# A change to a kernel

A Trainium2 kernel in raw Bass. Each change is traced through the code before it is run; then its result is given, and at the end why.

## The inputs

From the reference program:

~~~python
kernel_name = 'mk_xattn_seq_d2_seqx_r8_2d439c'
~~~

The reference program's inputs, by name, type and shape:

~~~text
x: float32 [8, 56, 256]
ctx_2048: float32 [8, 1500, 256]
mask_BxS2_bf1: bool [8, 1500]
L0_xattn_Wq: float32 [256, 256]
L0_xattn_Wk: float32 [256, 256]
L0_xattn_Wv: float32 [256, 256]
L0_xattn_Wo: float32 [256, 256]
L0_xattn_ln_gamma: float32 [256]
L0_xattn_ln_beta: float32 [256]
L0_xattn_gate: float32 [1]
L1_xattn_ln1_scale: float32 [256]
L1_xattn_ln1_offset: float32 [256]
L1_xattn_wq1: float32 [256, 2048]
L1_xattn_bq1: float32 [2048]
L1_xattn_wk1: float32 [256, 2048]
L1_xattn_bk1: float32 [2048]
L1_xattn_wv1: float32 [256, 2048]
L1_xattn_bv1: float32 [2048]
L1_xattn_wo1: float32 [2048, 256]
L1_xattn_bo1: float32 [256]
L1_xattn_bias_k1: float32 [1, 1, 16, 128]
L1_xattn_bias_v1: float32 [1, 1, 16, 128]
L1_xattn_ln2_scale: float32 [256]
L1_xattn_ln2_offset: float32 [256]
L1_xattn_wq2: float32 [256, 2048]
L1_xattn_bq2: float32 [2048]
L1_xattn_wk2: float32 [256, 2048]
L1_xattn_bk2: float32 [2048]
L1_xattn_wv2: float32 [256, 2048]
L1_xattn_bv2: float32 [2048]
L1_xattn_wo2: float32 [2048, 256]
L1_xattn_bo2: float32 [256]
L1_xattn_bias_k2: float32 [1, 1, 16, 128]
L1_xattn_bias_v2: float32 [1, 1, 16, 128]
L1_xattn_ln_mlp_scale: float32 [256]
L1_xattn_ln_mlp_offset: float32 [256]
L1_xattn_w_fc1: float32 [256, 1024]
L1_xattn_b_fc1: float32 [1024]
L1_xattn_w_fc2: float32 [1024, 256]
L1_xattn_b_fc2: float32 [256]
~~~

## The kernel

This version passes the check below. Parts that the changes do not touch are left out, as marked.

~~~python
from contextlib import ExitStack
import concourse.bass as bass
from concourse import mybir
F32 = mybir.dt.float32
F32R = mybir.dt.float32r
U8 = mybir.dt.uint8
ALU = mybir.AluOpType
ACT = mybir.ActivationFunctionType
AX = mybir.AxisListType
P = 128
B = 8
TQ = 56
D = 256
DH = D // P
S = 1500
H = 16
HD0 = D // H
K = 128
NQ = B * TQ
ROWS = H * TQ
TILES = ROWS // P
GT = B * TILES
CH = -(-S // P)
TAIL = S - (CH - 1) * P
SB = S // 3
GRP = CH // 3
F = 1024
EPS = 1e-5
QC = 2 * TQ
NS = 4
# ... lines 31 to 33 left out
def build(nc, io):
    with ExitStack() as ctx:
        def sb(name, shape, dt=F32):
            return ctx.enter_context(nc.sbuf_tensor(name, shape, dt))
        def sem(name):
            return ctx.enter_context(nc.semaphore(name))
        ps = ctx.enter_context(nc.psum_tensor("ps", [P, 8, 512], F32))
# ... lines 41 to 49 left out
        spare = sb("spare", [P, NS, 2 * P])
# ... lines 51 to 78 left out
                v = v.rearrange("p (a b) -> p a b", b=shape[1])
            if len(shape) == 3:
                v = v.rearrange("p (a b c) -> p a b c", b=shape[1], c=shape[2])
            return v
        prob = at(ar, 0, CH * P)
        mask_b = at(ar, 1536, S)
        rs_b = at(ar, 1536 + 1500, S)
        pt = at(rr, 0, 2, CH, P)
        qt = at(rr, 2 * CH * P, 6, DH, P)
        w0 = at(ar, 4536, 6, D)
        xc = at(ar, 0, DH, NQ)
        sq = at(ar, 896, DH, NQ)
        diag = at(ar, 1792, NQ // QC, QC)[0:QC]
        rs4 = at(ar, 2240, NQ // QC)[0:QC]
        ht = at(ar, 3136, DH, NQ)
        w_raw = at(ar, 4032, NS, 512)
        head_cols = spare[:, :, :].rearrange("p n (c k) -> p (n c) k", k=P)
        dk_raw = spare
        dk_prod = at(ar, 0, 2, P)
        g32 = at(ar, 0, 2, NQ)
        cx_flat = cx[:, :, :].rearrange("p c d -> p (c d)")
        w_s = at(cx_flat, 0, 2 * NS, 512)
        h1 = at(rr, 2048, 4, NQ)
        oh0 = at(cx_flat, 0, 2 * 3, DH * NQ)
        oh = at(rr, 3840, 2 * 2, DH * NQ)
        hs = at(rr, 3840, 2, DH, NQ)
        dv_m = at(rr, 3840 + 3584, 2, P)
        small = sb("small", [P, 2 * P + NQ])
        dv = small[0:80, 0:P]
        dv2 = small[0:80, P:2 * P]
        pb_f = small[0:80, 2 * P:2 * P + NQ]
        pb_s = sb("pb_s", [80, NQ], F32R)
# ... lines 111 to 117 stand in the diff
        cbv = sb("cbv", [H, 1])
        lb_s = sb("lb_s", [H, NQ])
        tiles_row = sb("tiles_row", [GT, P])
        NV = 0
        V = {}
        for n, w in (("g0", DH), ("b0", DH), ("s1", DH), ("o1", DH), ("s2", DH), ("o2", DH),
                     ("sm", DH), ("om", DH), ("bo1", DH), ("bo2", DH), ("bf2", DH), ("bf1", 8)):
            V[n] = vec[:, NV:NV + w]
            NV += w
        hb = sb("hb", [P, 4, H])
        gam_b = small[:, 0:D]
        names = """const_dma gate_dma seed fix ident_ready masks_ready gate_ready
            rawt_in raw_in stat_out stat_in mask_in mask_ready
            ct_hi ct_lo_v ct_lo_p cx_hi cx_lo_p cx_lo_v
            bn_done aggr_done std_ready stat_t stat_row at_p a_ready
            q_hi q_lo scores red neg_ready extra_exp exp_done sum_ready rinv_ready pb_ready
            tr p_hi p_lo pv o_low_ready o_ready o_t o_back
            w_in0 w_in1 w_in2 w_in3 w_hi w_lo dk_in0 dk_in1 dk_in2 dk_in3 dk_ready prod_ready u_ready
            oh_hi oh_lo dv_ready m1 h1_hi h1_lo gelu_done m2 qe_act qe_dve y_done x_ready
            ln_pe ln_dve ln_pow h_hi h_lo ht_ready h_split small_in small_dve small_pe small_dma phase out_done
            w0_in w0_even w0_hi w0_lo w0_mask w0_mean x_in fix_v""".split()
        s = {n: sem(n) for n in names}
        W0_M = 0
        W0_S = 1024
        QT0 = 3072
        X0 = QT0 + 4 * NQ
        M2_0 = H
        M1_0 = 2 + H
        assert X0 + 4 * NQ <= RR
        LN_V = 6
        STATS_AT = 1
        N_CONST = 17
        lb_d = io["lb_d"]
        pb_d = io["pb_d"]
        st_d = io["st_d"]
        block = ctx.enter_context(nc.Block())
        def f(v):
            return v.bitcast(F32)
# ... lines 156 to 159 left out
        def groups(eng, steps, group):
            last = steps // NS - 1
# ... lines 162 to 183 left out
        def _(sp):
            sp.dma_start(xt[:, :, :], io["xt"].rearrange("(e p) q -> p e q", p=P)).then_inc(s["x_in"], 16)
            sp.dma_start(w0[:, 0:2, :], io["wq0t"].rearrange("(e p) q -> p e q", p=P)).then_inc(s["w0_in"], 16)
            sp.dma_start(w0[:, 2:4, :], io["wk0"].rearrange("(e p) q -> p e q", p=P)).then_inc(s["w0_in"], 16)
            sp.dma_start(gam_b[:, :], io["g0row"].partition_broadcast(P)).then_inc(s["w0_in"], 16)
            def constants():
                n_const = 1
                for name, dst in (("g0", V["g0"]), ("b0", V["b0"]), ("s1", V["s1"]), ("o1", V["o1"]),
# ... lines 192 to 195 left out
                    sp.dma_start(dst, io[name]).then_inc(s["const_dma"], 16)
                    n_const += 1
                sp.dma_start(gate_t[:, 0:1], io["gate"].partition_broadcast(P)).then_inc(s["const_dma"], 16)
                assert n_const == N_CONST
            def load_context(r, b, nxt):
                bc = r * B + nxt
                src = io["ctx_t"][bass.ds(b, 1), :, :].rearrange("o (e p) t -> p (o e) t", p=P)
                body = io["ctx"][bass.ds(b, 1), 0:(CH - 1) * P, :].rearrange("o (c p) d -> p (o c) d", p=P)
                tail = io["ctx"][bass.ds(b, 1), (CH - 1) * P:S, :].rearrange("o p d -> p o d")
# ... lines 205 to 220 left out
            def load_mask(b):
                src = io["mask"][bass.ds(b, 1), :].rearrange("o t -> (o t)").partition_broadcast(P)
# ... lines 223 to 232 left out
            sp.dma_start(w0[:, 0:2, :], io["wv0t"].rearrange("(e p) q -> p e q", p=P)).then_inc(s["w0_in"], 16)
            sp.dma_start(w0[:, 2:4, :], io["wo0t"].rearrange("(e p) q -> p e q", p=P)).then_inc(s["w0_in"], 16)
            with sp.Fori(0, B - 1) as b:
                load_mask(b + 1)
                load_context(0, b + 1, b + 1)
                token_stats(b + 1)
            def step_weights(kind, i, n, base, slot, fresh):
                first, second = W1[(kind, i)]
                w0 = io[first].rearrange("(e p) k -> p e k", p=P)[:, :, bass.ds(n * P, P)]
                w1 = io[second][bass.ds(n * P, P), :]
                if kind == "a":
                    rows = [io[f"{name}{i}"].rearrange("h k -> (h k)")[bass.ds(n * P, P)].partition_broadcast(P)
                            for name in ("biask", "bk")]
                if not fresh:
                    wait_apart(sp, s["w_hi"], base + n - NS + 1)
                    wait_apart(sp, s["w_lo"], base + n - NS + 1)
                if not fresh and kind == "a" or kind == "o":
                    wait_apart(sp, s["prod_ready"], A_BASE[i] // 2 + (n - NS + 1 if kind == "a" else H))
                sp.dma_start(w_raw[:, slot, 0:D].rearrange("p (e k) -> p e k", e=DH), w0)\
                    .then_inc(s[f"w_in{slot}"], 16)
                sp.dma_start(w_raw[:, slot, D:2 * D], w1).then_inc(s[f"w_in{slot}"], 16)
                if kind == "a":
                    for c in (0, 1):
                        sp.dma_start(dk_raw[:, slot, c * P:(c + 1) * P], rows[c]).then_inc(s[f"dk_in{slot}"], 16)
            def first_weights(kind, i, base):
                for n in range(NS):
                    step_weights(kind, i, n, base, n, base == 0)
            def weights(kind, i, steps, base):
                if kind != "o":
                    first_weights(kind, i, base)
                with sp.Fori(1, steps // NS) as m:
                    for slot in range(NS):
                        step_weights(kind, i, NS * m + slot, base, slot, False)
            load_context(1, 0, 0)
            sp.wait_ge(s["w0_lo"], 4)
            for i in (1, 2):
# ... lines 269 to 293 stand in the diff
            sp.wait_ge(s["x_ready"], 8)
            sp.dma_start(io["out"].rearrange("(e p) q -> p e q", p=P), xt[:, :, :]).then_inc(s["out_done"], 16)
            sp.wait_ge(s["out_done"], 16)
        @block.gpsimd
        def _(pool):
            pool.memset(raw[:, CH - 1, :], 0.0).then_inc(s["seed"], 1)
            for t, v in ((ident[:, :], 0.0), (head_rows[:, :, 0], 1.0), (head_cols[:, :, :], 0.0),
                         (mean_w[:, :], 1.0 / D), (mhalf[:, :], -0.5), (o_row[:, :], 0.0), (mv[:, :, :], 1.0)):
                pool.memset(t, v).then_inc(s["fix"], 1)
            pool.wait_ge(s["fix"], 7)
            pool.affine_select(out=ident[:, :], in_=ident[:, :], compare_op=ALU.not_equal, fill=1.0,
                               base=0, pattern=[[-1, P]], channel_multiplier=1).then_inc(s["ident_ready"], 1)
            pool.affine_select(out=head_rows[:, :, 0], in_=head_rows[:, :, 0], compare_op=ALU.is_ge, fill=0.0,
                               base=0, pattern=[[-HD0, HPC]], channel_multiplier=1).then_inc(s["fix"], 1)
            pool.wait_ge(s["fix"], 8)
            pool.affine_select(out=head_rows[:, :, 0], in_=head_rows[:, :, 0], compare_op=ALU.is_ge, fill=0.0,
                               base=HD0 - 1, pattern=[[HD0, HPC]], channel_multiplier=-1).then_inc(s["fix"], 1)
            for m in range(HPC):
                pool.memset(head_cols[:, m, m * HD0:(m + 1) * HD0], 1.0).then_inc(s["fix"], 1)
            drain(pool, 1)
            def low0(n, src):
                pool.wait_ge(s["w0_hi"], n + 1)
                v = at(rr, W0_S, 4, 2 * D)[:, 2 * (n % 2):2 * (n % 2) + 2, :]
                pool.tensor_tensor(v[:, :, D:2 * D], src, f(v[:, :, 0:D]), ALU.subtract).then_inc(s["w0_lo"], 1)
            def norm_context(b):
                wait_apart(pool, s["aggr_done"], b + 1)
                pool.tensor_scalar(mv[:, 1, :], mv[:, 1, :], EPS, None, ALU.add).then_inc(s["std_ready"], 1)
                pool.wait_ge(s["std_ready"], 2 * b + 1)
                pool.tensor_tensor(mv[:, 1, :], mv[:, 1, :], mhalf[:, :], ALU.pow).then_inc(s["std_ready"], 1)
                pool.wait_ge(s["stat_in"], 16 * (b + 1))
                pool.wait_ge(s["rawt_in"], 16 * (b + 1))
                for e in range(DH):
                    pool.tensor_tensor(raw_t[:, e, :], raw_t[:, e, :], rs_b, ALU.mult).then_inc(s["at_p"], 1)
# ... lines 327 to 330 left out
            def split_ct(r, b):
# ... lines 332 to 334 left out
                pool.tensor_tensor(ct[:, 1, :, v], raw_t[:, :, v], f(ct[:, 0, :, v]), ALU.subtract)\
                    .then_inc(s["ct_lo_p"], 1)
            def split_cx(r, b):
                bc = r * B + b
                for k in (0, 2):
                    v = slice(GRP * k, GRP * (k + 1))
                    pool.wait_ge(s["cx_hi"], 3 * bc + k + 1)
                    pool.tensor_tensor(cx[:, v, D:2 * D], raw[:, v, :], f(cx[:, v, 0:D]), ALU.subtract)\
# ... lines 343 to 360 left out
            def step_splits(kind, i, steps, base):
                def step(n, m, slot):
                    pool.wait_ge(s["w_hi"], base + n + 1)
                    pool.tensor_tensor(w_s[:, 2 * slot + 1, :], w_raw[:, slot, :], f(w_s[:, 2 * slot, :]),
                                       ALU.subtract).then_inc(s["w_lo"], 1)
                    if kind == "a":
                        pool.wait_ge(s[f"dk_in{slot}"], 32 * (A_BASE[i] // 2 // NS + m + 1))
                        pool.tensor_tensor(dk_raw[:, slot, 0:P], dk_raw[:, slot, 0:P], dk_raw[:, slot, P:2 * P],
                                           ALU.subtract).then_inc(s["dk_ready"], 1)
                for n in range(NS - 1):
# ... lines 371 to 376 left out
                step(NS - 1, 0, NS - 1)
                if kind == "a":
                    whole_h(i - 1, V[f"o{i}"])
                with pool.Fori(1, steps // NS) as m:
                    for slot in range(NS):
                        step(NS * m + slot, m, slot)
# ... lines 383 to 386 left out
            for jc in (0, 1):
                for n in range(HPC):
                    if 8 * jc + n >= 2:
                        pool.wait_ge(s["m1"], M1_0 - 16 + 8 * jc + n - 1)
# ... lines 391 to 405 left out
        def three(eng, out, w_hi, w_lo, x_hi, x_lo, start, stop):
            eng.matmul(out, w_hi, x_hi, start=start, stop=False, skip_group_check=True)
            eng.matmul(out, w_hi, x_lo, start=False, stop=False, skip_group_check=True)
            return eng.matmul(out, w_lo, x_hi, start=False, stop=stop, skip_group_check=True)
        @block.tensor
        def _(pe):
# ... lines 412 to 422 left out
            for jc in range(2):
                for e in range(DH):
                    mm = three(pe, ps[:, jc, 0:NQ], wq[:, e, P * jc:P * jc + P], wq[:, e, D + P * jc:D + P * jc + P],
                               xs[:, 0, e * NQ:(e + 1) * NQ], xs[:, 1, e * NQ:(e + 1) * NQ], e == 0, e == DH - 1)
                mm.then_inc(s["m1"], 1)
            for h in range(H):
# ... lines 429 to 436 left out
                for e in range(DH):
                    mm = three(pe, ps[:, 2 + 2 * (h % 2) + e, 0:NQ], wm[:, e * P:e * P + P],
                               wm[:, D + e * P:D + e * P + P], q_s[:, 0, jc * NQ:(jc + 1) * NQ],
                               q_s[:, 1, jc * NQ:(jc + 1) * NQ], True, True)
                mm.then_inc(s["m2"], 1)
# ... lines 442 to 444 left out
            def scores(r, b, t, g, j):
# ... lines 446 to 461 left out
                for e in range(DH):
                    mm = three(pe, ps[:, j, 0:SB], qt[:, 2 * q, e, :], qt[:, 2 * q + 1, e, :],
                               ct[:, 0, e, v], ct[:, 1, e, v], e == 0, e == DH - 1)
                mm.then_inc(s["scores"], 1)
            def transposes(r, g, k):
# ... lines 467 to 469 left out
                for c in range(GRP * k, GRP * (k + 1)):
                    mm = pe.transpose(ps[:, 3 + k, (c % GRP) * P:(c % GRP) * P + P], prob[:, c * P:(c + 1) * P],
                                      ident[:, :])
                mm.then_inc(s["tr"], 1)
            def turn_output(r, g):
# ... lines 475 to 477 left out
                for e in range(DH):
                    mm = pe.transpose(ps[:, 7, e * P:(e + 1) * P], o_row[:, e * P:(e + 1) * P], ident[:, :])
                mm.then_inc(s["o_t"], 1)
            def weighted(r, b, t, g):
                gg, bc = r * GT + g, r * B + b
                pe.wait_ge(s["o_ready"], r * (GT + 1) + g + 1)
                for c in range(CH):
                    n = P if c < CH - 1 else TAIL
                    if c % GRP == 0:
                        pe.wait_ge(s["p_hi"], 3 * gg + c // GRP + 1)
                        pe.wait_ge(s["p_lo"], 3 * gg + c // GRP + 1)
                        if t == 0:
                            pe.wait_ge(s["cx_hi"], 3 * bc + c // GRP + 1)
                            if c // GRP == 1:
                                pe.wait_ge(s["cx_lo_v"], bc + 1)
                            else:
                                pe.wait_ge(s["cx_lo_p"], 2 * bc + 1 + c // GRP // 2)
                    pe.matmul(ps[:, 6, :], pt[0:n, 0, c, :], cx[0:n, c, :], start=c == 0, stop=False,
                              skip_group_check=True)
                    mm = pe.matmul(ps[:, 6, 0:D], pt[0:n, 1, c, :], cx[0:n, c, 0:D], start=False,
                                   stop=c == CH - 1, skip_group_check=True)
                mm.then_inc(s["pv"], 1)
            def batch(r, b, last):
                for t in range(TILES):
                    g = TILES * b + t
                    nb, nt = (b, t + 1) if t < TILES - 1 else (b + 1, 0)
                    for k in range(3):
                        if not (last and t == TILES - 1):
                            scores(r, nb, nt, g + 1, k)
                        transposes(r, g, k)
                    if r == 0 and t == 3 and not last:
                        turn_stats(b + 1, r * (GT + 1) + g)
                    turn_output(r, g - 1)
                    weighted(r, b, t, g)
            def run(r):
                if r:
                    pe.wait_ge(s["u_ready"], H * r)
                    pe.wait_ge(s["ht_ready"], DH * r)
                    for e in range(DH):
                        mm = pe.matmul(ps[0:H, 3, 0:NQ], u_k[:, e, :], ht[:, e, :], start=e == 0, stop=e == DH - 1)
                    mm.then_inc(s["small_pe"], 1)
# ... lines 519 to 525 stand in the diff
                batch(r, B - 1, True)
                turn_output(r, GT - 1)
            run(0)
            drain(pe, 3)
            pe.wait_ge(s["w0_even"], 4)
            for e in range(DH):
                pe.matmul(ps[:, 4, 0:D], mean_w[:, :], w0[:, 4 + e, :], start=e == 0, stop=e == DH - 1)
            for jc in (0, 1):
                for e in range(DH):
                    mm = pe.matmul(ps[:, 5, jc:jc + 1], w0[:, e, P * jc:P * jc + P], V["b0"][:, e:e + 1],
                                   start=e == 0, stop=e == DH - 1)
            mm.then_inc(s["w0_mean"], 1)
            for h in range(H):
                jc = h // HPC
                wm = at(rr, W0_M + 512 * (h % 2), 4, P)
                ohs = oh0[:, 2 * (h % 3):2 * (h % 3) + 2, :]
                pe.wait_ge(s["w0_mask"], H + h + 1)
                pe.wait_ge(s["oh_hi"], h + 1)
                pe.wait_ge(s["oh_lo"], h + 1)
                for e in range(DH):
                    mm = three(pe, ps[:, jc, 0:NQ], wm[:, 2 * e, :], wm[:, 2 * e + 1, :],
                               ohs[:, 0, e * NQ:(e + 1) * NQ], ohs[:, 1, e * NQ:(e + 1) * NQ],
                               h % HPC == 0 and e == 0, h % HPC == HPC - 1 and e == DH - 1)
                mm.then_inc(s["m1"], 1)
            pe.wait_ge(s["h1_lo"], 4)
            pe.wait_ge(s["w0_lo"], 4)
            wo = at(rr, W0_S + 1024, 2, 2 * D)
            o_s = at(rr, QT0, 2, 2 * NQ)
            for e in range(DH):
                for jc in (0, 1):
                    mm = three(pe, ps[:, 2 + e, 0:NQ], wo[:, jc, e * P:e * P + P], wo[:, jc, D + e * P:D + e * P + P],
                               o_s[:, 0, jc * NQ:(jc + 1) * NQ], o_s[:, 1, jc * NQ:(jc + 1) * NQ], jc == 0, jc == 1)
            mm.then_inc(s["y_done"], 1)
            drain(pe, 4)
            def norm(n):
                for e in range(DH):
                    mm = pe.matmul(ps[:, 0, 0:NQ], mean_w[:, :], xt[:, e, :], start=e == 0, stop=e == DH - 1)
                mm.then_inc(s["ln_pe"], 1)
                pe.wait_ge(s["ln_dve"], LN_V * n + 2)
                for c in range(NQ // QC):
                    for e in range(DH):
                        mm = pe.matmul(ps[0:QC, 1, c:c + 1], sq[:, e, QC * c:QC * (c + 1)], mean_w[:, 0:1],
                                       start=e == 0, stop=e == DH - 1)
                mm.then_inc(s["ln_pe"], 1)
                pe.wait_ge(s["ln_dve"], LN_V * n + 4)
                pe.matmul(ps[:, 2, 0:NQ], mean_w[0:QC, :], diag.rearrange("p c q -> p (c q)"), start=True, stop=True)\
                    .then_inc(s["ln_pe"], 1)
                pe.wait_ge(s["h_lo"], DH * (n + 1))
            def first_product(kind, base, n, slot, fresh):
                pe.wait_ge(s["w_lo"], base + n + 1)
                if not fresh:
                    pe.wait_ge(s["h1_lo"], 4 + base + n - 1)
                w = w_s[:, 2 * slot:2 * slot + 2, 0:D]
                slot %= 2
                out = ps[:, slot, 0:NQ]
                if kind == "o":
                    i = O_BASE_I[base]
                    pe.wait_ge(s["oh_hi"], H * i + n + 1)
                    pe.wait_ge(s["oh_lo"], H * i + n + 1)
                    x = oh[:, 2 * slot:2 * slot + 2, :]
                else:
                    x = hs[:, :, :, :].rearrange("p s e q -> p s (e q)")
                for e in range(DH):
# ... lines 589 to 598 stand in the diff
                slot %= 2
                if kind == "a" and not fresh:
                    pe.wait_ge(s["qe_act"], H * i + n - 1)
                    pe.wait_ge(s["qe_dve"], H * i + n - 1)
                for e in range(DH):
                    out = ps[:, 2 + 2 * slot + e, 0:NQ] if kind == "a" else ps[:, 6 + e, 0:NQ]
                    mm = three(pe, out, w[:, 0, e * P:e * P + P], w[:, 1, e * P:e * P + P], h1[:, 2 * slot, :],
                               h1[:, 2 * slot + 1, :], kind == "a" or first, kind == "a" or last)
                mm.then_inc(s["m2"], 1)
            def products(kind, i, steps, base):
                def group(m, first, last):
                    for slot in range(NS):
# ... lines 611 to 619 stand in the diff
                products("a", i, H, A_BASE[i])
                drain(pe, 3 * i + 2)
# ... lines 622 to 629 stand in the diff
            products("m", 0, F // P, M_BASE)
            drain(pe, 11)
        @block.scalar
        def _(act):
            drain(act, 1)
            act.wait_ge(s["x_in"], 16)
            act.activation(at(rr, X0, 2, DH * NQ)[:, 0, :], xt[:, :, :].rearrange("p e q -> p (e q)"), ACT.Copy)\
                .then_inc(s["h_split"], 1)
            def high0(n, src):
                v = at(rr, W0_S, 4, 2 * D)[:, 2 * (n % 2):2 * (n % 2) + 2, 0:D]
                act.activation(v, src, ACT.Copy).then_inc(s["w0_hi"], 1)
            act.wait_ge(s["w0_in"], 48)
            high0(0, w0[:, 0:2, :])
            act.wait_ge(s["w0_even"], 3)
            high0(1, w0[:, 2:4, :])
            for jc in (0, 1):
                act.wait_ge(s["m1"], jc + 1)
                act.activation(at(rr, QT0, 4, NQ)[:, jc, :], ps[:, jc, 0:NQ], ACT.Copy, scale=SCALE0)\
                    .then_inc(s["h1_hi"], 1)
            def q_back(h, bank, scale, done):
                dst = qo_head(h)[:, 0, :, :]
                wait_apart(act, s["m2"], done)
                act.activation(dst, ps[:, bank, 0:NQ].rearrange("p (b q) -> p b q", b=B), ACT.Copy, scale=scale)\
                    .then_inc(s["qe_act"], 1)
            def turn_stats(b):
                act.wait_ge(s["stat_t"], b + 1)
                act.wait_ge(s["stat_out"], 16 * b)
                act.activation(mv_row[:, :], ps[0:CH, 7, 256:256 + P], ACT.Copy).then_inc(s["stat_row"], 1)
            for h in range(H):
                q_back(h, 2 + 2 * (h % 2), 1.0, h + 1)
                if h == STATS_AT:
                    turn_stats(0)
# ... lines 662 to 750 left out
            def split_heads(i, n, slot, fresh):
                dst = (oh if i else oh0)[:, 2 * slot, :]
                src = qo_head(n)
                if not fresh:
                    wait_apart(act, s["m1"], M1_0 + O_BASE[i] + n - 1 if i else 2 + n - 2)
# ... lines 756 to 765 left out
            for jc in (0, 1):
                act.wait_ge(s["m1"], 2 + HPC * (jc + 1))
# ... lines 768 to 775 left out
            def first_split(kind, i, base, n, slot, fresh):
                src = ps[:, slot, 0:NQ]
                if kind == "m":
# ... lines 779 to 781 left out
                    wait_apart(act, s["m1"], M1_0 + base + n + 1)
                    act.activation(g32[:, slot, :], src, ACT.Gelu, bias=col)\
                        .then_inc(s["h1_hi"], 1)
                else:
# ... lines 786 to 788 left out
                    wait_apart(act, s["m1"], M1_0 + base + n + 1)
                    act.activation(h1[:, 2 * slot, :], src, ACT.Identity, bias=col).then_inc(s["h1_hi"], 1)
            def products(kind, i, steps, base):
                def high_weights(n, m, slot):
                    act.wait_ge(s[f"w_in{slot}"], 32 * (base // NS + m + 1))
                    if not isinstance(n, int) or n >= NS:
                        act.wait_ge(s["m2"], M2_0 + base + n - NS + 1)
                    act.activation(w_s[:, 2 * slot, :], w_raw[:, slot, :], ACT.Copy).then_inc(s["w_hi"], 1)
                def group(m, first, last):
                    for slot in range(NS):
                        n = NS * m + slot
                        if kind == "o" and not (last and slot >= NS - 2):
                            split_heads(i, n + 2, slot % 2, False)
                        if not (last and slot == NS - 1):
                            first_split(kind, i, base, n + 1, (slot + 1) % 2, first and slot == 0)
                        if not (last and slot):
                            high_weights(n + NS - 1, m + (1 if slot else 0), (slot + NS - 1) % NS)
                        if kind == "a":
                            q_back(n, 2 + 2 * (slot % 2), SCALE, M2_0 + base + n + 1)
                for n in range(NS - 1):
# ... lines 809 to 829 left out
        def _(dve):
            drain(dve, 1)
            for p0 in (0, 32, 64):
                dve.tensor_copy(hsel[p0:p0 + 32, :], ident[p0:p0 + 32, p0:p0 + H])
# ... lines 834 to 844 left out
            dve.tensor_tensor(x_s[:, 1, :], xt[:, :, :].rearrange("p e q -> p (e q)"), f(x_s[:, 0, :]), ALU.subtract)\
# ... lines 846 to 853 left out
            for jc in (0, 1):
                dve.wait_ge(s["h1_hi"], jc + 1)
                dve.scalar_tensor_tensor(out=q_s[:, 2 + jc, :], in0=ps[:, jc, 0:NQ], scalar=SCALE0,
                                         in1=f(q_s[:, jc, :]), op0=ALU.mult, op1=ALU.subtract)\
# ... lines 858 to 890 left out
            def split_ct(r, b):
                bc = r * B + b
                for j in (0, 2):
                    v = slice(SB * j, SB * (j + 1))
                    dve.wait_ge(s["ct_hi"], 3 * bc + j + 1)
                    dve.tensor_tensor(ct[:, 1, :, v], raw_t[:, :, v], f(ct[:, 0, :, v]), ALU.subtract)\
                        .then_inc(s["ct_lo_v"], 1)
            def split_cx(r, b):
                v = slice(GRP, 2 * GRP)
                dve.wait_ge(s["cx_hi"], 3 * (r * B + b) + 2)
                dve.tensor_tensor(cx[:, v, D:2 * D], raw[:, v, :], f(cx[:, v, 0:D]), ALU.subtract)\
                    .then_inc(s["cx_lo_v"], 1)
            def split_q(r, t, g):
# ... lines 904 to 906 left out
                dve.tensor_tensor(qt[:, 2 * q + 1, :, :], qo_tile(g), f(qt[:, 2 * q, :, :]), ALU.subtract)\
# ... lines 908 to 944 left out
            def low_probs(r, g, k):
# ... lines 946 to 948 left out
                dve.tensor_tensor(pt[:, 1, v, :], ps[:, 3 + k, :].rearrange("p (c q) -> p c q", q=P),
                                  f(pt[:, 0, v, :]), ALU.subtract).then_inc(s["p_lo"], 1)
# ... lines 951 to 964 left out
                        split_q(r, (t + 2) % TILES, g + 2)
                    if r == 0 and not last:
                        if t == 1:
                            load_stats(b + 1, 0, 5)
                        if t == 2:
                            load_stats(b + 1, 5, CH)
                    if t == 5 and not last:
                        split_ct(r, b + 1)
                    dve.wait_ge(s["o_low_ready"], gg + 1)
                    dve.wait_ge(s["rinv_ready"], gg + 1)
                    dve.wait_ge(s["o_t"], r * (GT + 1) + g + 1)
                    dve.scalar_tensor_tensor(out=o_row[:, :], in0=ps[:, 6, 0:D], scalar=rinv[:, :], in1=o_low[:, :],
                                             op0=ALU.mult, op1=ALU.add).then_inc(s["o_ready"], 1)
                    if not end:
                        sums(r, g + 1)
                    if r == 0 and not last and t >= 4:
                        scale_tokens(b + 1, t - 4)
                    if t == TILES - 1 and not last:
                        split_cx(r, b + 1)
            def run(r):
                dve.memset(prob[:, S:CH * P], 0.0)
                dve.memset(o_row[:, :], 0.0).then_inc(s["o_ready"], 1)
                split_q(r, 0, 0)
                split_q(r, 1, 1)
                if r == 0:
                    split_ct(r, 0)
                    mask_bias(0)
                    for k in range(3):
                        scale_tokens(0, k)
                split_cx(r, 0)
                for k in range(3):
                    row_max(r, 0, k)
# ... lines 997 to 1003 stand in the diff
                    batch(r, b, False)
                batch(r, B - 1, True)
            def split_heads(i, n, slot):
                dve.wait_ge(s["oh_hi"], H * i + n + 1)
                v = (oh if i else oh0)[:, 2 * slot:2 * slot + 2, :]
                v = v.rearrange("p s (e b q) -> p s e b q", e=DH, b=B)
                for e in range(DH):
                    ins = dve.tensor_tensor(v[:, 1, e, :, :], qo_head(n)[:, e, :, :], f(v[:, 0, e, :, :]), ALU.subtract)
                ins.then_inc(s["oh_lo"], 1)
            run(0)
            drain(dve, 3)
            dve.wait_ge(s["w0_in"], 80)
            for e in range(DH):
                ins = dve.tensor_scalar(w0[:, 4 + e, :], w0[:, e, :], V["g0"][:, e:e + 1], None, ALU.mult)
            ins.then_inc(s["w0_even"], 1)
            dve.wait_ge(s["w0_mean"], 1)
            dve.tensor_copy(bias0[:, :], ps[:, 5, 0:2])
            dve.tensor_tensor(w0[:, 4:6, :], w0[:, 4:6, :], ps[:, 4:5, 0:D].to_broadcast([P, DH, D]), ALU.subtract)\
                .then_inc(s["w0_even"], 1)
            for h in range(H):
                split_heads(0, h, h % 3)
            for jc in (0, 1):
                dve.wait_ge(s["h1_hi"], 2 + jc + 1)
                dve.scalar_tensor_tensor(out=q_s[:, 2 + jc, :], in0=ps[:, jc, 0:NQ], scalar=bias0[:, jc:jc + 1],
                                         in1=f(q_s[:, jc, :]), op0=ALU.add, op1=ALU.subtract).then_inc(s["h1_lo"], 1)
            dve.wait_ge(s["y_done"], 1)
            for e in range(DH):
                dve.scalar_tensor_tensor(out=xt[:, e, :], in0=ps[:, 2 + e, 0:NQ], scalar=gate_t[:, 1:2],
                                         in1=xt[:, e, :], op0=ALU.mult, op1=ALU.add).then_inc(s["x_ready"], 1)
            drain(dve, 4)
            def norm(n, scale, offset):
                k = LN_V * n
                dve.wait_ge(s["ln_pe"], 3 * n + 1)
                dve.tensor_tensor(xc, xt[:, :, :], ps[:, 0:1, 0:NQ].to_broadcast([P, DH, NQ]), ALU.subtract)\
# ... lines 1038 to 1054 left out
                for e in range(DH):
                    dve.wait_ge(s["h_hi"], DH * n + e + 1)
                    dve.scalar_tensor_tensor(out=hs[:, 1, e, :], in0=ht[:, e, :], scalar=offset[:, e:e + 1],
                                             in1=f(hs[:, 0, e, :]), op0=ALU.add, op1=ALU.subtract)\
                        .then_inc(s["h_lo"], 1)
            def first_split(kind, i, base, n, slot, fresh):
                dve.wait_ge(s["h1_hi"], 4 + base + n + 1)
                if kind == "m":
# ... lines 1063 to 1066 left out
                    dve.tensor_tensor(h1[:, 2 * slot + 1, :], g32[:, slot, :], f(h1[:, 2 * slot, :]), ALU.subtract)\
                        .then_inc(s["h1_lo"], 1)
                else:
                    col = hb[:, 2 * (i - 1) + (kind == "o"), bass.ds(n, 1)]
                    dve.scalar_tensor_tensor(out=h1[:, 2 * slot + 1, :], in0=ps[:, slot, 0:NQ], scalar=col,
                                             in1=f(h1[:, 2 * slot, :]), op0=ALU.add, op1=ALU.subtract)\
                        .then_inc(s["h1_lo"], 1)
            def extra_key(i, n, slot):
                j = A_BASE[i] // 2 + n
                dve.wait_ge(s["dk_ready"], j + 1)
                if not isinstance(j, int) or j:
                    dve.wait_ge(s["u_ready"], j)
                dve.tensor_tensor(dk_prod, w_raw[:, slot, 0:D].rearrange("p (e k) -> p e k", e=DH),
                                  dk_raw[:, slot:slot + 1, 0:P].to_broadcast([P, DH, P]), ALU.mult).then_inc(s["prod_ready"], 1)
                dve.wait_ge(s["prod_ready"], j + 1)
                dve.tensor_reduce(u_k[:, :, bass.ds(n, 1)], dk_prod, AX.X, ALU.add).then_inc(s["u_ready"], 1)
            def extra_value(i, n, slot, fresh):
                if not fresh:
                    dve.wait_ge(s["m1"], M1_0 + O_BASE[i] + n - 1)
                dve.tensor_scalar(dv_m[0:80, slot, :], dvr[:, :], hsel[0:80, bass.ds(n, 1)], None, ALU.mult)\
                    .then_inc(s["dv_ready"], 1)
            def products(kind, i, steps, base):
                def group(m, first, last):
                    for slot in range(NS):
                        n = NS * m + slot
                        if kind == "o" and not (last and slot >= NS - 2):
                            split_heads(i, n + 2, slot % 2)
                            extra_value(i, n + 2, slot % 2, False)
                        if not (last and slot == NS - 1):
                            if kind == "a":
                                extra_key(i, n + 1, (slot + 1) % NS)
                            first_split(kind, i, base, n + 1, (slot + 1) % 2, first and slot == 0)
                        if kind == "a":
                            dve.wait_ge(s["m2"], M2_0 + base + n + 1)
                            q_back(n, 3 + 2 * (slot % 2), SCALE)
                if kind == "o":
# ... lines 1103 to 1108 stand in the diff
                first_split(kind, i, base, 0, 0, True)
                groups(dve, steps, group)
            def add_output(bias, base, steps):
                dve.wait_ge(s["m2"], M2_0 + base + steps)
                for e in range(DH):
                    dve.scalar_tensor_tensor(out=xt[:, e, :], in0=ps[:, 6 + e, 0:NQ], scalar=bias[:, e:e + 1],
                                             in1=xt[:, e, :], op0=ALU.add, op1=ALU.add).then_inc(s["x_ready"], 1)
# ... lines 1116 to 1122 stand in the diff
                dve.wait_ge(s["fix_v"], 9 * (i - 1) + 1)
                dve.tensor_tensor(cb[:, 3 * P:4 * P], cb[:, 3 * P:4 * P], cb[:, 0:P], ALU.mult).then_inc(s["fix_v"], 1)
                dve.wait_ge(s["fix_v"], 9 * (i - 1) + 2)
                dve.tensor_reduce(cbv[:, :], cb[:, 3 * P:4 * P], AX.X, ALU.add).then_inc(s["small_dve"], 1)
                drain(dve, 3 * i + 2)
                dve.wait_ge(s["small_dve"], sd + 1)
# ... lines 1129 to 1155 stand in the diff
            norm(2, V["sm"], V["om"])
            products("m", 0, F // P, M_BASE)
            add_output(V["bf2"], M_BASE, F // P)
            drain(dve, 11)
def kernel(**inputs):
    import numpy as np
    import concourse.bacc as bacc
    from concourse.bass_utils import run_bass_kernel_spmd
    x = {k: np.asarray(v) for k, v in inputs.items()}
    l0, l1 = "L0_xattn_", "L1_xattn_"
    def cols(a, n):
        return np.ascontiguousarray(a.reshape(n, -1).T)
    ctx = x["ctx_2048"]
    arrays = {
        "xt": np.ascontiguousarray(x["x"].reshape(NQ, D).T),
        "ctx": np.ascontiguousarray(ctx),
        "ctx_t": np.ascontiguousarray(ctx.transpose(0, 2, 1)),
        "mask": np.ascontiguousarray(x["mask_BxS2_bf1"]).view(np.uint8),
        "gate": x[l0 + "gate"].reshape(1),
        "wq0t": np.ascontiguousarray(x[l0 + "Wq"].T),
        "wk0": np.ascontiguousarray(x[l0 + "Wk"]),
        "wv0t": np.ascontiguousarray(x[l0 + "Wv"].T),
        "wo0t": np.ascontiguousarray(x[l0 + "Wo"].T),
        "g0row": x[l0 + "ln_gamma"],
        "g0": cols(x[l0 + "ln_gamma"], 2), "b0": cols(x[l0 + "ln_beta"], 2),
        "sm": cols(x[l1 + "ln_mlp_scale"], 2), "om": cols(x[l1 + "ln_mlp_offset"], 2),
        "fc1": np.ascontiguousarray(x[l1 + "w_fc1"]), "fc2": np.ascontiguousarray(x[l1 + "w_fc2"]),
        "bf1": cols(x[l1 + "b_fc1"], 8), "bf2": cols(x[l1 + "b_fc2"], 2),
    }
    for i in (1, 2):
        arrays.update({
            f"s{i}": cols(x[f"{l1}ln{i}_scale"], 2), f"o{i}": cols(x[f"{l1}ln{i}_offset"], 2),
# ... lines 1188 to 1191 left out
            f"bq{i}": cols(x[f"{l1}bq{i}"], H), f"bv{i}": cols(x[f"{l1}bv{i}"], H),
            f"bq{i}h": x[f"{l1}bq{i}"].reshape(H, K), f"bv{i}h": x[f"{l1}bv{i}"].reshape(H, K),
            f"bk{i}": x[f"{l1}bk{i}"].reshape(H, K),
            f"biask{i}": x[f"{l1}bias_k{i}"].reshape(H, K), f"biasv{i}": x[f"{l1}bias_v{i}"].reshape(H, K),
# ... lines 1196 to 1198 left out
    io = {}
    for name, a in arrays.items():
        io[name] = nc.dram_tensor(f"in_{name}", a.shape, mybir.dt.from_np(a.dtype), kind="ExternalInput").ap()
    io["out"] = nc.dram_tensor("out_yt", (D, NQ), F32, kind="ExternalOutput").ap()
    io["lb_d"] = nc.dram_tensor("lb_scratch", (B * ROWS,), F32).ap()
    io["pb_d"] = nc.dram_tensor("pb_scratch", (B * ROWS,), F32).ap()
    io["st_d"] = nc.dram_tensor("stat_scratch", (CH, P), F32).ap()
    build(nc, io)
    r = run_bass_kernel_spmd(nc, [{f"in_{n}": a for n, a in arrays.items()}], core_ids=[0])
    return np.ascontiguousarray(r.results[0]["out_yt"].T).reshape(B, TQ, D)
~~~

## The check

Each version is built for the chip and then run in the instruction-level simulator with its race detector on. The run must end, and the outputs must be finite and agree with the reference within bounds. A version can fail by a data race, a semaphore race, a deadlock, NaN or inf, wrong values, a read of memory that it has not written, or a refusal by the build. The simulator fills memory that was never written with NaN and refuses most reads of bytes that still belong to an earlier tile.

## Change 1, to the kernel above

~~~diff
--- before.py
+++ after.py
@@ -111,7 +111,6 @@
         dvr = sb("dvr", [80, P])
         dv_hi = sb("dv_hi", [80, P], F32R)
         mask_u8 = sb("mask_u8", [P, S], U8)
-        tmp16 = sb("tmp16", [H, 1])
         hsel = sb("hsel", [96, H])
         u_k = sb("u_k", [P, DH, H])
         cb = sb("cb", [H, 4 * P])
@@ -269,25 +268,27 @@
                 weights("a", i, H, A_BASE[i])
                 for n, name in enumerate((f"bq{i}h", f"biask{i}", f"bk{i}")):
                     sp.dma_start(cb[:, n * P:(n + 1) * P], io[name]).then_inc(s["small_in"], 16)
-                sp.wait_ge(s["small_dve"], 6 * (i - 1) + 2)
+                sp.wait_ge(s["small_dve"], 5 * (i - 1) + 2)
                 sp.dma_start(lb_d.rearrange("(b h q) -> h b q", b=B, h=H),
                              lb_s[:, :].rearrange("h (b q) -> h b q", b=B)).then_inc(s["small_dma"], 16)
                 sp.wait_ge(s["small_dma"], 96 * (i - 1) + 16)
                 sp.dma_start(tiles_row[:, :], lb_d.rearrange("(g p) -> g p", p=P)).then_inc(s["small_dma"], 16)
                 first_weights("o", i, O_BASE[i])
+                sp.wait_ge(s["fix_v"], 9 * (i - 1) + 5)
+                for p0 in (0, 32, 64):
+                    sp.dma_start(dv[p0:p0 + H, :], io[f"biasv{i}"]).then_inc(s["small_in"], 16)
+                    sp.dma_start(dv2[p0:p0 + H, :], io[f"bv{i}h"]).then_inc(s["small_in"], 16)
                 with sp.Fori(0, B - 1) as b:
                     load_context(i, b + 1, b + 1)
                 if i == 1:
                     load_context(2, 0, 0)
                 sp.wait_ge(s["phase"], 4 * (3 * i + 3))
-                sp.wait_ge(s["small_dve"], 6 * (i - 1) + 4)
+                sp.wait_ge(s["small_dve"], 5 * (i - 1) + 4)
                 sp.dma_start(pb_d.rearrange("(g p) -> g p", p=P), tiles_row[:, :]).then_inc(s["small_dma"], 16)
                 sp.wait_ge(s["small_dma"], 96 * (i - 1) + 48)
                 for p0 in (0, 32, 64):
                     sp.dma_start(pb_f[p0:p0 + H, :].rearrange("h (b q) -> h b q", b=B),
                                  pb_d.rearrange("(b h q) -> h b q", b=B, h=H)).then_inc(s["small_dma"], 16)
-                    sp.dma_start(dv[p0:p0 + H, :], io[f"biasv{i}"]).then_inc(s["small_in"], 16)
-                    sp.dma_start(dv2[p0:p0 + H, :], io[f"bv{i}h"]).then_inc(s["small_in"], 16)
                 weights("o", i, H, O_BASE[i])
                 sp.wait_ge(s["phase"], 4 * (3 * i + 4))
             weights("m", 0, F // P, M_BASE)
@@ -519,7 +520,7 @@
                 for j in range(3):
                     scores(r, 0, 0, 0, j)
                 if r:
-                    pe.wait_ge(s["small_dma"], 96 * (r - 1) + 32)
+                    pe.wait_ge(s["small_dma"], 95 * (r - 1) + 32)
                     pe.transpose(ps[:, 3, 0:GT], tiles_row[:, :], ident[0:GT, 0:GT]).then_inc(s["small_pe"], 1)
                 with pe.Fori(0, B - 1) as b:
                     batch(r, b, False)
@@ -589,10 +590,12 @@
                     mm = three(pe, out, w[:, 0, e * P:e * P + P], w[:, 1, e * P:e * P + P],
                                x[:, 0, e * NQ:(e + 1) * NQ], x[:, 1, e * NQ:(e + 1) * NQ], e == 0,
                                e == DH - 1 and kind != "o")
-                if kind == "o":
-                    pe.wait_ge(s["dv_ready"], H * (i - 1) + n + 1)
-                    mm = pe.matmul(out, dv_m[0:80, slot, :], pb_s[:, :], start=False, stop=True, skip_group_check=True)
-                mm.then_inc(s["m1"], 1)
+                if kind != "o":
+                    mm.then_inc(s["m1"], 1)
+            def extra_product(i, n, slot):
+                pe.wait_ge(s["dv_ready"], H * (i - 1) + n + 1)
+                pe.matmul(ps[:, slot % 2, 0:NQ], dv_m[0:80, slot % 2, :], pb_s[:, :], start=False, stop=True,
+                          skip_group_check=True).then_inc(s["m1"], 1)
             def second_product(kind, i, base, n, slot, first, last, fresh):
                 pe.wait_ge(s["h1_lo"], 4 + base + n + 1)
                 w = w_s[:, 2 * slot:2 * slot + 2, D:2 * D]
@@ -611,9 +614,16 @@
                         n = NS * m + slot
                         end = last and slot == NS - 1
                         if not end:
-                            first_product(kind, base, n + 1, (slot + 1) % NS, first and slot == 0)
+                            if not (kind == "o" and first and slot == 0):
+                                first_product(kind, base, n + 1, (slot + 1) % NS, first and slot == 0)
+                            if kind == "o":
+                                extra_product(i, n + 1, (slot + 1) % NS)
                         second_product(kind, i, base, n, slot, first and slot == 0, end, first and slot < 2)
                 first_product(kind, base, 0, 0, True)
+                if kind == "o":
+                    first_product(kind, base, 1, 1, True)
+                    pe.wait_ge(s["small_dve"], 5 * i)
+                    extra_product(i, 0, 0)
                 groups(pe, steps, group)
             for i in (1, 2):
                 norm(i - 1)
@@ -622,8 +632,6 @@
                 run(i)
                 drain(pe, 3 * i + 3)
                 pe.transpose(ps[0:GT, 2, 0:P], pbq[:, :], ident[:, :]).then_inc(s["small_pe"], 1)
-                pe.wait_ge(s["small_dve"], 6 * (i - 1) + 5)
-                pe.wait_ge(s["small_dve"], 6 * (i - 1) + 6)
                 products("o", i, H, O_BASE[i])
                 drain(pe, 3 * i + 4)
             norm(2)
@@ -997,7 +1005,7 @@
                 if r:
                     dve.wait_ge(s["small_pe"], 3 * (r - 1) + 2)
                     dve.tensor_copy(lbq[:, :], ps[:, 3, 0:GT]).then_inc(s["small_dve"], 1)
-                    dve.wait_ge(s["small_dve"], 6 * (r - 1) + 3)
+                    dve.wait_ge(s["small_dve"], 5 * (r - 1) + 3)
                 neg_max(r, 0)
                 sums(r, 0)
                 with dve.Fori(0, B - 1) as b:
@@ -1103,6 +1111,11 @@
                     for n in (0, 1):
                         split_heads(i, n, n)
                         extra_value(i, n, n, True)
+                    dve.wait_ge(s["small_dma"], 96 * i)
+                    dve.tensor_copy(pb_s[:, :], pb_f).then_inc(s["fix_v"], 1)
+                    dve.wait_ge(s["fix_v"], 9 * i)
+                    dve.tensor_tensor(pb_s[32:64, :], pb_f[32:64, :], f(pb_s[32:64, :]), ALU.subtract)\
+                        .then_inc(s["small_dve"], 1)
                 if kind == "a":
                     split_ct(i, 0)
                     extra_key(i, 0, 0)
@@ -1116,7 +1129,7 @@
             for i in (1, 2):
                 norm(i - 1, V[f"s{i}"], V[f"o{i}"])
                 products("a", i, H, A_BASE[i])
-                sd = 6 * (i - 1)
+                sd = 5 * (i - 1)
                 dve.wait_ge(s["small_in"], 144 * (i - 1) + 48)
                 dve.tensor_tensor(cb[:, 3 * P:4 * P], cb[:, P:2 * P], cb[:, 2 * P:3 * P], ALU.subtract)\
                     .then_inc(s["fix_v"], 1)
@@ -1129,27 +1142,21 @@
                 dve.wait_ge(s["small_pe"], 3 * (i - 1) + 1)
                 dve.tensor_scalar(lb_s[:, :], ps[0:H, 3, 0:NQ], cbv[:, :], SCALE, ALU.add, ALU.mult)\
                     .then_inc(s["small_dve"], 1)
+                for v in (dv, dv2, pb_f):
+                    dve.memset(v, 0.0).then_inc(s["fix_v"], 1)
                 run(i)
                 drain(dve, 3 * i + 3)
-                for v in (dv, dv2, pb_f):
-                    dve.memset(v, 0.0).then_inc(s["fix_v"], 1)
-                dve.wait_ge(s["fix_v"], 9 * (i - 1) + 5)
                 dve.wait_ge(s["small_pe"], 3 * (i - 1) + 3)
                 dve.tensor_copy(tiles_row[:, :], ps[0:GT, 2, 0:P]).then_inc(s["small_dve"], 1)
                 dve.wait_ge(s["small_in"], 144 * i)
-                dve.wait_ge(s["small_dma"], 96 * i)
-                dve.tensor_copy(pb_s[:, :], pb_f).then_inc(s["fix_v"], 1)
                 dve.tensor_tensor(dv2, dv, dv2, ALU.subtract).then_inc(s["fix_v"], 1)
+                dve.wait_ge(s["fix_v"], 9 * (i - 1) + 6)
+                dve.tensor_copy(dv_hi[:, :], dv2).then_inc(s["fix_v"], 1)
                 dve.wait_ge(s["fix_v"], 9 * (i - 1) + 7)
-                dve.tensor_tensor(pb_s[32:64, :], pb_f[32:64, :], f(pb_s[32:64, :]), ALU.subtract)\
-                    .then_inc(s["small_dve"], 1)
-                dve.tensor_copy(dv_hi[:, :], dv2).then_inc(s["fix_v"], 1)
-                dve.wait_ge(s["fix_v"], 9 * (i - 1) + 8)
                 dve.tensor_copy(dvr[0:64, :], f(dv_hi[0:64, :]))
                 dve.tensor_tensor(dvr[64:80, :], dv2[64:80, :], f(dv_hi[64:80, :]), ALU.subtract)\
                     .then_inc(s["fix_v"], 1)
-                dve.wait_ge(s["fix_v"], 9 * (i - 1) + 9)
-                dve.tensor_copy(tmp16[:, :], cbv[:, :]).then_inc(s["small_dve"], 1)
+                dve.wait_ge(s["fix_v"], 9 * (i - 1) + 8)
                 products("o", i, H, O_BASE[i])
                 add_output(V[f"bo{i}"], O_BASE[i], H)
                 drain(dve, 3 * i + 4)
~~~

### Trace

1. Hunks in diff order.
 - SBUF: `tmp16` is dropped.
 - sync: `small_dve` stride goes 6 to 5. The `dv`/`dv2` loads move ahead of the context loop, behind `fix_v` 9(i-1)+5.
 - tensor `run`: the `small_dma` wait goes from `96 * (r - 1) + 32` to `95 * (r - 1) + 32`.
 - tensor `first_product`: the `dv_m` x `pb_s` matmul moves to `extra_product` (banks 0 and 1), which carries the "o" increment of `m1`.
 - tensor `products`: the first two "o" products are hoisted, followed by a `small_dve` 5i wait. Two `small_dve` waits after the `pbq` transpose go.
 - vector `run`: stride 5.
 - vector `products`: the `pb_s` copy and subtract arrive after the two `split_heads`/`extra_value` pairs.
 - vector main: `sd` stride 5, the memsets of `dv`, `dv2`, `pb_f` move before `run(i)`, and the `fix_v` waits are renumbered.

2. `small_dve` per layer. The increments are the `cbv` reduce (1), `lb_s` (2), `lbq` (3), the `tiles_row` copy (4) and the `pb_s` subtract (5). For i=1 sync waits on 2 and 4, vector on 1 and 3, tensor on 5. For i=2 they are 7, 9, 6, 8 and 10. All match.

3. `fix_v` per layer. The increments are `cb` subtract 1, `cb` multiply 2, memsets 3 to 5, `dv2` subtract 6, `dv_hi` 7, `dvr` 8, `pb_s` copy 9. The waits 1, 2, 5 (sync), 6, 7, 8 and `9 * i` agree. Layer 2 starts from 9, since `dve.wait_ge(s["fix_v"], 9 * i)` stood at the end of layer 1's chain. No wait is short.

4. Can the earlier memsets destroy live bytes of `small`? In layer 1 the previous user is `gam_b`, loaded under `w0_in`, and vector waits for `w0_in` 80 and passes `drain(dve, 3)`, `drain(dve, 4)` and `drain(dve, 5)` first. In layer 2 the last readers of `dv`, `dv2` and `pb_f` are vector instructions of layer 1, whose completions its `fix_v` and `small_dve` chain and the later drains cover. The layer 1 loads were waited for with `small_in` 144 and `small_dma` 96. The new loads are behind `sp.wait_ge(s["fix_v"], 9 * (i - 1) + 5)`, and the `pb_f` loads follow on the same queue. The consumer has `dve.wait_ge(s["small_in"], 144 * i)`: 48 from `cb` plus six loads of 16. Partitions 16 to 31 and 48 to 63 of the three views come from the memsets. Closed.

5. Does sync's new wait make a cycle? The memsets follow `lb_s`, which needs `small_pe` 3(i-1)+1, and tensor issues that before waiting for `tiles_row`. Sync's earlier `small_dve` +2 comes from the same `lb_s`, and `first_weights("o")` depends only on finished "a" work. Vector reaches the memsets without needing the context transfers behind sync's wait. No cycle.

6. Hoisted products, by hand for i=1. Tensor runs n=0 into bank 0 and n=1 into bank 1, each starting its own group. It waits `small_dve` 5, then `extra_product(0, 0)` closes bank 0 and raises `m1`. In the first group at slot 0 the repeat of n=1 is skipped, `extra_product(1, 1)` closes bank 1, and `second_product(0)` follows. At slot 1, `first_product` of n=2 waits `h1_lo` 4+base+1, so bank 0 has been read by both ScalarE and VectorE. A middle trip, n=7 at slot 3: n=8 goes to slot 0 and bank 0, gated by `h1_lo` 4+base+7, after which its extra matmul follows. At the last, n=15, neither is issued. That makes sixteen `m1` increments in order 0 to 15. The Trainium skill's PSUM page says a `first_mm` clears only its own bank, so two open groups in two banks are sound.

7. Could vector and tensor block each other? Vector's two prologue pairs need `oh_hi` `H * i + 1` and `H * i + 2` (fresh) and no `m1`. `pb_s` needs `small_dma` 96i, which needs the `tiles_row` copy (+4) and phase 3i+3, both before `products("o")` on vector. Tensor then gets 5i. `extra_value(2)` waits `m1` for n=0, raised by `extra_product(0, 0)`. Progress holds.

8. With both waits after the transpose removed, who orders `dvr` and `pb_s` for the matmul? `dv_m` is covered by `dv_ready`, raised after the wait for `dvr` at 9(i-1)+8. `pb_s` is covered by `small_dve` 5i; its copy completed before the subtract under `fix_v` 9i. The subtract's three operands all start at partition 32. The bank 2 transpose is read under `small_pe` 3i; "o" second products use banks 6 and 7. Closed.

9. `pe.wait_ge(s["small_dma"], 95 * (r - 1) + 32)`. The increments per layer are lb 16, tiles 32, pb 48, then three loads to 96. At r=1 the wait is 32, as before. At r=2 it is 127, where the `tiles_row` load takes the count from 112 to 128. Can anything other than that load meet it? Sync waits for 112 (96+16) before issuing the load and issues no further increment until phase 9. So the earlier transfers alone cannot meet 127, and neither can a later one.

10. Can the load meet it early? The Trainium skill's DMA page says each engine posts +1 and only the full 16 means all data landed. The load has 56 rows, so k is 14; two counts come at once, and 127 means thirteen engines have landed. On silicon the last engine's four rows may be stale under the transpose. This is a real weakness of the changed line. In the code the increment is a single `.then_inc(s["small_dma"], 16)`; if the simulator applies it as one step, 127 is reached only at 128, by one unique increment, and the ordering is the same as before. Printed lines do not show which model it uses.

11. Weighing. Steps 2 to 8 leave the restructuring consistent. The one doubtful place is 127 in layer 2. If counts arrive one by one it is a race on `tiles_row`, or a semaphore race; if the 16 arrives whole, it is harmless. No earlier or later increment can satisfy the wait, and no value is off otherwise. The riskiest new access is the tensor engine's read of `pb_s` in `extra_product`, closed by `pe.wait_ge(s["small_dve"], 5 * i)`. A pass is narrowly the likeliest single result, with a race on `tiles_row` as the alternative.

Verdict before the run: it passes the check (chance of passing: 52 in 100).

### Result

The version failed with a semaphore race.

~~~text
SemaphoreRace: PE (I-4620) waits for semaphore $179 small_dma >= 127, which can be met part-way through SP (I-620) (incremented it to 112), SP (I-622) (incremented it to 128): on hardware the wait may pass before all of it has landed.
~~~

## Trying a fix

Step 10 found this: at r=2, `95 * (r - 1) + 32` gives the message's PE wait of 127, between SP's 112 and the `tiles_row` load's 128. The repair must count that load whole; stride 96 does. The other printed `small_dma` waits already use 96.

~~~diff
--- before.py
+++ after.py
@@ -521,5 +521,5 @@
                     scores(r, 0, 0, 0, j)
                 if r:
-                    pe.wait_ge(s["small_dma"], 95 * (r - 1) + 32)
+                    pe.wait_ge(s["small_dma"], 96 * (r - 1) + 32)
                     pe.transpose(ps[:, 3, 0:GT], tiles_row[:, :], ident[0:GT, 0:GT]).then_inc(s["small_pe"], 1)
                 with pe.Fori(0, B - 1) as b:
~~~

The wait becomes 32 at r=1 and 128 at r=2, the exact totals after each `tiles_row` load, so the transpose follows the whole load. Six transfers of 16 per layer keep the stride at 96. No storage or increment changes. The remaining risk is a second fault in the moved memsets or hoisted products that the first stop hid; the recounted `small_dve`, `fix_v` and `m1` totals agree, so a pass is likely. Chance of passing: 92 in 100.

The patched version passed the check.

The run confirms that the whole `tiles_row` load is now counted and that no second fault appears in the simulator; the patched version was not run on a chip. The patch cures the fault and restores one line only: the moved loads and memsets, the hoisted products and the smaller `small_dve` stride stay, and no overlap of the change is given up. No run tested those hunks one by one.

## Why change 1 failed

The deciding rule comes from the Trainium skill's DMA page: a DMA's semaphore climbs as its engines finish separately, and only the full increment means that all data has landed. Before the change, the stride equalled what the six DMAs of a layer add, so the threshold fell on the end of the load in both layers.

On hardware the result could be wrong (not run): the transpose can read `tiles_row` while one engine's share is still in flight, so values left in `tiles_row` from layer 1 may enter layer 2's `lbq`.

The trace in hindsight. Steps 9 and 10 found the line and its arithmetic, and step 10 even cited the rule that only the full 16 counts. The error is in the end of step 10 and in step 11: a single `.then_inc(s["small_dma"], 16)` was taken as perhaps one step in the simulator, so a known hardware race was weighed as possibly harmless. The check is stated to run with its race detector on and lists a semaphore race as a failure; 127 is no multiple of 16, and the DMA page says to wait for multiples of 16. That was enough to forecast a semaphore race.

The restructuring that steps 2 to 8 judged consistent passed as part of the patched version.

To carry over. When a change alters the stride of a DMA semaphore wait, evaluate it on every trip: a threshold that lies inside some DMA's increment, not at a full sum of 16s, is a semaphore race where the wait may pass before all of that increment has landed, even when only that DMA can reach it.
